# A change to a kernel

A Trainium2 kernel in raw Bass. Each change is traced through the code before it is run; then its result is given, and at the end why.

## The inputs

From the reference program:

~~~python
kernel_name = 'mk_cond_resid_d4_seqx_r8_717b29'
~~~

The reference program's inputs, by name, type and shape:

~~~text
x: float32 [32, 32, 512]
itok_B_0_15: int32 [32]
itok_B_0_2: int32 [32]
itok_B_3_7: int32 [32]
itok_Bx16_0_63: int32 [32, 16]
itok_B_207_1644: int32 [32]
L0_cond_weights: float32 [16, 32, 32]
L1_cond_W: float32 [512, 512]
L1_cond_lora_A: float32 [5, 512, 32]
L1_cond_lora_B_w: float32 [512, 32]
L2_cond_weight: float32 [8, 512, 512]
L3_cond_Wq: float32 [4096, 512]
L3_cond_Wk: float32 [1024, 512]
L3_cond_Wv: float32 [1024, 512]
L3_cond_Wo: float32 [512, 4096]
L3_cond_q_norm_w: float32 [128]
L3_cond_k_norm_w: float32 [128]
L3_cond_k_cache: float32 [64, 32, 8, 128]
L3_cond_v_cache: float32 [64, 32, 8, 128]
~~~

## The kernel

This version passes the check below. Parts that the changes do not touch are left out, as marked.

~~~python
from contextlib import ExitStack
import concourse.bass as bass
import numpy as np
from concourse import mybir
F32 = mybir.dt.float32
F32R = mybir.dt.float32r
I32 = mybir.dt.int32
ALU = mybir.AluOpType
ACT = mybir.ActivationFunctionType
AX_X = mybir.AxisListType.X
P = 128
BANK = 512
B, S, H = 32, 32, 512
TOK = B * S
TT = TOK // P
BT = P // S
KC = H // P
NS0 = 16
NL, R = 5, 32
LR = NL * R
NE = 8
D, HQ, HK = 128, 32, 8
REP = HQ // HK
QW = REP * D
WE = QW + 2 * D
QK = QW + D
PAGES, PS, NPP = 64, 32, 16
L = NPP * PS
KEYS = L + S
NCH = L // P
PPT = P // PS
ST = REP * S + S
THETA, EPS = 10000.0, 1e-6
SCALE = float(1.0 / np.sqrt(D))
HALF = D // 2
MASKED = 1e30
MAGIC = 1.5 * 2.0**23
TWO_PI_HI = 6.28125
TWO_PI_LO = float(2.0 * np.pi - TWO_PI_HI)
PI_IN = float(np.nextafter(np.float32(np.pi), np.float32(0.0)))
def f32(ap):
    return ap.bitcast(F32)
class Bench:
    def __init__(self, nc, ctx, prefix):
        self.nc, self.ctx, self.prefix = nc, ctx, prefix
    def sb(self, name, shape, dt=F32):
        return self.ctx.enter_context(self.nc.sbuf_tensor(f"{self.prefix}_{name}", shape, dt))
    def psum(self, name, shape):
        return self.ctx.enter_context(self.nc.psum_tensor(f"{self.prefix}_{name}", shape, F32))
    def sem(self, name):
        return self.ctx.enter_context(self.nc.semaphore(f"{self.prefix}_{name}"))
def three_pass(pe, out, w_hi, w_lo, x_hi, x_lo, first, last):
    pe.matmul(out, w_lo, x_hi, start=first, stop=False)
    pe.matmul(out, w_hi, x_lo, start=False, stop=False)
    return pe.matmul(out, w_hi, x_hi, start=False, stop=last)
def stage_rope(nc, inp, tabs):
    with ExitStack() as ctx:
        m = Bench(nc, ctx, "rope")
# ... lines 59 to 79 left out
            def _(sp):
                sp.dma_start(inv[:], inp["rope_inv_freq"].partition_broadcast(P)).then_inc(landed, 16)
                sp.dma_start(w[:, 0, :], inp["L3_cond_q_norm_w"].partition_broadcast(P)).then_inc(landed, 16)
                sp.dma_start(w[:, 1, :], inp["L3_cond_k_norm_w"].partition_broadcast(P)).then_inc(landed, 16)
                sp.dma_start(len_i[:], inp["itok_B_207_1644"].partition_broadcast(P)).then_inc(landed, 16)
            @block.gpsimd
            def _(pool):
                nc.gpsimd.iota(pos_i[:], pattern=[[0, 1]], base=0, channel_multiplier=1).then_inc(iota_done, 1)
# ... lines 88 to 127 left out
            def _(act):
                act.wait_ge(angle, 1)
                nc.scalar.activation(sin[:], red[:], ACT.Sin).then_inc(trig, 1)
                act.wait_ge(angle, 2)
                nc.scalar.activation(cos[:], red[:], ACT.Sin).then_inc(trig, 1)
def stage_layers(nc, inp, ident, xT_hi, xT_lo, x3_d):
    with ExitStack() as ctx:
# ... lines 135 to 154 left out
        XM = BT * (P + S)
        x2m = m.sb("x2m", [P, 2, KC, XM])
        ps = [m.psum(f"ps{i}", [P, BANK]) for i in range(8)]
# ... lines 158 to 204 left out
            def _(sp):
                sp.dma_start(idx[:, 0, :], inp["itok_B_0_15"].rearrange("(a b) -> a b", a=1)).then_inc(idx_in, 16)
                sp.dma_start(idx[:, 1, :], inp["itok_B_3_7"].rearrange("(a b) -> a b", a=1)).then_inc(idx_in, 16)
                sp.dma_start(x[:], inp["x"].rearrange("(t b) c h -> (b c) t h", b=BT)).then_inc(x_in, 16)
                sp.dma_start(w1n[:], inp["L1_cond_W"].rearrange("(o p) i -> p o i", p=P)).then_inc(w1_in, 16)
                for l in range(NL):
                    sp.dma_start(a_n[:, :, l * R:(l + 1) * R],
                                 inp["L1_cond_lora_A"][l].rearrange("(k p) r -> p k r", p=P)).then_inc(small_in, 16)
                sp.dma_start(bw_n[:], inp["L1_cond_lora_B_w"].rearrange("(o p) r -> p o r", p=P)).then_inc(small_in, 16)
                sp.dma_start(lab_i[:], inp["itok_B_0_2"].partition_broadcast(P)).then_inc(small_in, 16)
                for e in range(NE):
                    if e >= 2:
                        sp.wait_ge(written, pos_of[("W2T", (e - 2) * KC + KC - 1)] + 1)
                    sp.dma_start(w2n[:, e % 2], inp["L2_cond_weight"][e].rearrange("(o p) i -> p o i", p=P)).then_inc(w2_in[e % 2], 16)
                for t in range(TT):
                    sp.wait_ge(x_new, 2 * TT + t + 1)
                    sp.dma_start(x3_d[t], x[:, t, :]).then_inc(x3_out, 16)
                sp.wait_ge(x3_out, 16 * TT)
            @block.gpsimd
            def _(pool):
                nc.gpsimd.memset(w0[:], 0.0).then_inc(w0_zero, 1)
                nc.gpsimd.memset(ident[:], 0.0).then_inc(ident_made, 1)
                pool.wait_ge(ident_made, 1)
                nc.gpsimd.affine_select(out=ident[:], in_=ident[:], compare_op=ALU.not_equal, fill=1.0, base=0,
                                        pattern=[[-1, P]], channel_multiplier=1).then_inc(ident_made, 1)
                nc.gpsimd.memset(x2m[:], 0.0).then_inc(x2m_zero, 1)
                nc.gpsimd.iota(lab_of[:], pattern=[[1, NL], [0, R]], base=0, channel_multiplier=0,
                               allow_small_or_imprecise_dtypes=True).then_inc(x2m_zero, 1)
# ... lines 233 to 306 left out
            def _(act):
                act.wait_ge(idx_in, 32)
                act.wait_ge(w0_zero, 1)
                for b in range(B):
                    s = act.value_load(idx[0:1, 0, b:b + 1], min_val=0, max_val=NS0 - 1)
                    t, r = b // BT, slice((b % BT) * S, (b % BT + 1) * S)
                    act.dma_start(w0[r, t, r], inp["L0_cond_weights"][bass.ds(s, 1)].rearrange("a c d -> (a c) d")).then_inc(w0_in, 16)
                for i, u in enumerate(uses):
                    bank, kind, j = ps[i % 8], *u
                    if u in split_no:
                        act.wait_ge(written, i + 1)
                        if kind == "W1T":
                            dst = w1_hi[:, j, :]
                            src = bank[:]
                        else:
                            if kind == "x3T" and j == 0:
                                act.wait_ge(x_new, 2 * TT)
                            dst = xT_hi[:, :, j * P:(j + 1) * P]
                            src = bank[:].rearrange("p (k t) -> p k t", k=KC)
                        act.activation(dst, src, ACT.Copy).then_inc(split_hi, 1)
                    elif kind == "BwT":
                        act.wait_ge(written, i + 1)
                        rows = P if j == 0 else R
                        act.activation(bw_t[0:rows, j, :], bank[0:rows, :], ACT.Copy).then_inc(bw_ready, 1)
                    elif kind == "W2T" and j % 2 == 0:
                        act.wait_ge(written, i + 1)
                        act.activation(w2t[:, j // KC, j % KC, :], bank[:], ACT.Copy).then_inc(w2_act, 1)
# ... lines 334 to 382 left out
                            dst = x2m[:, j % 2, k, :].rearrange("p (b c) -> p b c", c=P + S)[:, :, 0:S]
                            t = v.tensor_copy(dst, bank[:, k * P:(k + 1) * P].rearrange("p (b c) -> p b c", c=S))
                        t.then_inc(x2m_ready, 1)
def stage_project(nc, inp, ident, xT_hi, xT_lo, tabs, qk_d, v_d, kt_d):
    N = HK * TT
    with ExitStack() as ctx:
        m = Bench(nc, ctx, "prj")
# ... lines 390 to 403 left out
        qst = [m.sb(f"qst{i}", [P, BT, ST]) for i in range(2)]
        vst = [m.sb(f"vst{i}", [P, D]) for i in range(4)]
        ps = [m.psum(f"ps{i}", [P, 2 * BANK]) for i in range(2)]
# ... lines 407 to 423 left out
        q_staged = m.sem("q_staged")
        stage_free = m.sem("stage_free")
        kst_free = m.sem("kst_free")
        stored = m.sem("stored")
# ... lines 428 to 431 left out
        WJ = KC + 2
        UNROLL = 2 * TT
        def job_of(c, g, last_head):
            return WJ + c * (WJ + 2) + g - (WJ if last_head else 0)
        def loop(eng, body):
            last = HK // 2 - 1
            with eng.Fori(0, last) as it:
                for j in range(UNROLL):
                    body(it, j, False)
            for j in range(UNROLL):
                body(last, j, True)
        with nc.Block() as block:
            @block.sync
            def _(sp):
# ... lines 446 to 459 left out
                def body(it, j, tail):
                    n, c, t, slot = it * UNROLL + j, it * 2 + j // TT, j % TT, j // TT
                    if t == 0 and not tail:
                        sp.wait_ge(job_t, job_of(c, 0, False))
                        load_w(c + 2, slot)
                    sp.wait_ge(q_staged, n + 3)
                    dst = qk_d[t * BT:(t + 1) * BT, bass.ds(c, 1)].rearrange("b a d x -> d (b a) x")
                    sp.dma_start(dst, qst[j % 2][:]).then_inc(stored, 16)
                    sp.wait_ge(v_staged, n + 1)
                    sp.dma_start(v_d[t, :, bass.ds(c * D, D)], vst[j % 4][:]).then_inc(stored, 16)
                    sp.wait_ge(stored, (n + 1) * 32)
                    sp.sem_inc(stage_free, 1)
                    if t >= TT - 2:
                        u = t % 2
                        k = c * 2 + u
                        last_head = tail and slot == 1
                        sp.wait_ge(job_act, job_of(c, WJ + u, last_head) + 1)
                        sp.wait_ge(job_dve, job_of(c, WJ + u, last_head) + 1)
                        dst = kt_d[bass.ds(k * PPT, PPT)].rearrange("g d x -> d g x")
                        sp.dma_start(dst, kst[u][:].rearrange("p g h t -> p g (h t)")).then_inc(k_stored, 16)
                        if not last_head:
                            load_k(k + 2, u)
                        sp.wait_ge(k_stored, (k + 1) * 16)
                        sp.sem_inc(kst_free, 1)
# ... lines 484 to 512 left out
                def body(it, j, tail):
                    n, c, t, slot = it * UNROLL + j, it * 2 + j // TT, j % TT, j // TT
                    last_head = tail and slot == 1
                    if t >= WJ or not last_head:
                        pe.wait_ge(job_dve, job_of(c, t, last_head))
                        pe.wait_ge(job_act, job_of(c, t, last_head))
                        if t == 0:
                            pe.wait_ge(w_in[1 - slot], (it + 1 + slot) * 48)
                        if t < WJ:
                            weight_job(t, 1 - slot)
                        else:
                            pe.wait_ge(kn_in[t % 2], (c + 1) * 16)
                            cache_job(t % 2)
                    if not (tail and j >= UNROLL - 2):
                        pe.wait_ge(roped, n + 1)
                        pe.wait_ge(v_staged, n + 1)
                        multiply(j + 2)
                    pe.wait_ge(normed, n + 1)
                    pe.wait_ge(q_staged, n + 2)
                    for h in range(REP + 1):
                        o = pt[:, h * P:(h + 1) * P]
                        last = pe.transpose(o, qn[j % 2][:, h * P:(h + 1) * P], ident[:])
                    last.then_inc(turned, 1)
# ... lines 536 to 546 left out
            def _(act):
                act.sem_inc(q_staged, 2)
                for g in range(WJ):
                    hi, _, bank = split_of(g, 0)
                    act.wait_ge(job_t, g + 1)
                    act.activation(hi, bank, ACT.Copy).then_inc(job_act, 1)
                def squares(j, n):
                    act.wait_ge(mm_done, n + 1)
                    if not isinstance(n, int) or n >= 2:
                        act.wait_ge(reduced, n - 1)
                    act.activation(sq[j % 2][:, 0:QW], ps[j % 2][:, 0:QW], ACT.Square).then_inc(q_squared, 1)
                    act.wait_ge(k_roped, n + 1)
                    act.activation(sq[j % 2][:, QW:QK], ps[j % 2][:, QW:QK], ACT.Square).then_inc(squared, 1)
                    if not isinstance(n, int) or n >= 4:
                        act.wait_ge(stage_free, n - 1)
                    act.activation(vst[j % 4][:], ps[j % 2][:, QK:WE], ACT.Copy).then_inc(v_staged, 1)
                squares(0, 0)
                squares(1, 1)
                def body(it, j, tail):
                    n, c, t, slot = it * UNROLL + j, it * 2 + j // TT, j % TT, j // TT
                    last_head = tail and slot == 1
                    if t >= WJ or not last_head:
                        act.wait_ge(job_t, job_of(c, t, last_head) + 1)
                        if t < WJ:
                            hi, _, bank = split_of(t, 1 - slot)
                            act.activation(hi, bank, ACT.Copy).then_inc(job_act, 1)
                        else:
                            act.wait_ge(kst_free, c * 2 + t % 2 + 1)
                            dst, bank = keys_of(0, t % 2)
                            act.activation(dst, bank, ACT.Copy).then_inc(job_act, 1)
                    if not (tail and j >= UNROLL - 2):
                        squares(j + 2, n + 2)
                    act.wait_ge(turned, n + 1)
                    act.wait_ge(stage_free, n + 1)
                    q_src = pt[:, 0:QW].rearrange("p (h b t) -> p b h t", h=REP, b=BT)
                    k_src = pt[:, QW:QK].rearrange("p (b t) -> p b t", b=BT)
                    act.activation(qst[j % 2][:, :, 0:REP * S].rearrange("p b (h t) -> p b h t", h=REP), q_src, ACT.Copy)
                    act.activation(qst[j % 2][:, :, REP * S:ST], k_src, ACT.Copy).then_inc(q_staged, 1)
                loop(act, body)
            @block.vector
            def _(dve):
# ... lines 588 to 592 left out
                def rope(j, n):
# ... lines 594 to 607 left out
                    v.tensor_tensor(b[:, :, lo], q[:, :, hi], sn_q[:, t:t + 1, lo].broadcast_to([P, REP, HALF]), ALU.mult)
                    v.tensor_tensor(b[:, :, hi], q[:, :, lo], sn_q[:, t:t + 1, hi].broadcast_to([P, REP, HALF]), ALU.mult).then_inc(roped, 1)
                    dve.wait_ge(squared, n + 1)
                    v.tensor_reduce(ss[s][:], sq[s][:].rearrange("p (h d) -> p h d", h=REP + 1), AX_X, ALU.add).then_inc(reduced, 1)
                rope(0, 0)
                rope(1, 1)
                def body(it, j, tail):
                    n, c, t, slot = it * UNROLL + j, it * 2 + j // TT, j % TT, j // TT
                    last_head = tail and slot == 1
                    if t >= WJ or not last_head:
                        if t < WJ:
                            hi, lo, bank = split_of(t, 1 - slot)
                            dve.wait_ge(job_act, job_of(c, t, last_head) + 1)
                            v.tensor_tensor(lo, bank, f32(hi), ALU.subtract).then_inc(job_dve, 1)
                        else:
                            dve.wait_ge(job_t, job_of(c, t, last_head) + 1)
                            dve.wait_ge(kst_free, c * 2 + t % 2 + 1)
                            dst, bank = keys_of(1, t % 2)
                            v.tensor_copy(dst, bank).then_inc(job_dve, 1)
                    if not (tail and j >= UNROLL - 2):
                        rope(j + 2, n + 2)
                loop(dve, body)
            @block.gpsimd
            def _(pool):
                g = nc.gpsimd
                g.memset(power[:], -0.5)
                g.memset(floor[:], D * EPS).then_inc(pool_step, 1)
                pool.wait_ge(pool_step, 1)
                def body(it, j, tail):
                    n, s = it * UNROLL + j, j % 2
                    pool.wait_ge(roped, n + 1)
                    g.tensor_tensor(ta[s][:], ta[s][:], tb[s][:], ALU.add).then_inc(pool_step, 1)
                    pool.wait_ge(reduced, n + 1)
                    pool.wait_ge(q_staged, n + 1)
                    g.tensor_tensor(rs[s][:], ss[s][:], floor[:], ALU.add).then_inc(pool_step, 1)
                    pool.wait_ge(pool_step, n * 3 + 3)
                    g.tensor_tensor(rstd[s][:], rs[s][:], power[:], ALU.pow).then_inc(pool_step, 1)
                    pool.wait_ge(pool_step, n * 3 + 4)
                    r = rstd[s][:].rearrange("p (h a) -> p h a", a=1).broadcast_to([P, REP + 1, D])
                    rows = lambda x: x[s][:].rearrange("p (h d) -> p h d", h=REP + 1)
                    g.tensor_tensor(rows(qn), rows(ta), r, ALU.mult).then_inc(normed, 1)
                loop(pool, body)
def stage_attend(nc, inp, ident, qk_d, v_d, kt_d, o_d):
    GROUP = 4
    UNROLL = 2 * HK
    N = B * HK
    AHEAD = 3
    with ExitStack() as ctx:
        m = Bench(nc, ctx, "att")
        kT = [m.sb(f"kT{i}", [P, NPP, HK, PS]) for i in range(2)]
        vc = [m.sb(f"vc{i}", [P, NCH, HK * D]) for i in range(2)]
        qk = [m.sb(f"qk{i}", [P, HK, ST]) for i in range(2)]
        vn = [m.sb(f"vn{i}", [S, HK * D]) for i in range(2)]
        table = m.sb("table", [1, B * NPP], I32)
        len_i = m.sb("len_i", [P, B], I32)
        lens = m.sb("lens", [P, B])
        key_no = m.sb("key_no", [P, KEYS])
        mask = [m.sb(f"mask{i}", [P, KEYS]) for i in range(2)]
        neg = [m.sb(f"neg{i}", [P, KEYS]) for i in range(2)]
        nmax = [m.sb(f"nmax{i}", [P, 1]) for i in range(2)]
        prob = [m.sb(f"prob{i}", [P, KEYS]) for i in range(2)]
        total = [m.sb(f"total{i}", [P, 1]) for i in range(2)]
        inv = [m.sb(f"inv{i}", [P, 1]) for i in range(2)]
        pT = m.sb("pT", [P, NCH + 1, P])
        ost = [m.sb(f"ost{i}", [P, HK, P]) for i in range(2)]
        ps = [m.psum(f"ps{i}", [P, 2 * BANK]) for i in range(2)]
        pa = m.psum("pa", [P, BANK])
        pb = m.psum("pb", [P, BANK])
        po = [m.psum(f"po{i}", [P, BANK]) for i in range(2)]
        NA = 2
# ... lines 678 to 680 left out
        kq_in = [m.sem(f"kq_in{i}") for i in range(2)]
        v_in = [m.sem(f"v_in{i}") for i in range(2)]
        numbered = m.sem("numbered")
        masked = m.sem("masked")
        scored = m.sem("scored")
        maxed = m.sem("maxed")
        exped = m.sem("exped")
        inverted = m.sem("inverted")
# ... lines 689 to 693 left out
        o_staged = m.sem("o_staged")
        o_stored = m.sem("o_stored")
        ost_free = m.sem("ost_free")
        v_pages = inp["L3_cond_v_cache"].rearrange("g s h d -> g s (h d)")
        with nc.Block() as block:
            @block.sync
            def _(sp):
                sp.dma_start(table[:], inp["itok_Bx16_0_63"].rearrange("(a b) j -> a (b j)", a=1)).then_inc(table_in, 16)
                sp.dma_start(len_i[:], inp["itok_B_207_1644"].partition_broadcast(P)).then_inc(lens_in, 16)
                sp.wait_ge(table_in, 16)
                sp.sem_inc(ost_free, 2)
                def load(b, slot):
                    sp.dma_start(qk[slot][:], qk_d[bass.ds(b, 1)].rearrange("a h d x -> d (a h) x")).then_inc(kq_in[slot], 16)
                    for j in range(NPP):
                        g = sp.value_load(table[0:1, bass.ds(b * NPP + j, 1)], min_val=0, max_val=PAGES - 1)
                        sp.dma_start(kT[slot][:, j].rearrange("p h t -> p (h t)"),
                                     kt_d[bass.ds(g, 1)].rearrange("a d x -> (a d) x")).then_inc(kq_in[slot], 16)
                load(0, 0)
                load(1, 1)
                def body(it, tail):
                    for slot in range(2):
                        b = it * 2 + slot
                        if not tail:
                            sp.wait_ge(scored, b * HK + HK)
                            load(b + 2, slot)
                        sp.wait_ge(o_staged, (b + 1) * (HK // GROUP) + 2)
                        sp.dma_start(o_d[bass.ds(b, 1)].rearrange("a d x -> (a d) x"),
                                     ost[slot][:].rearrange("p h x -> p (h x)")).then_inc(o_stored, 16)
                        sp.wait_ge(o_stored, (b + 1) * 16)
                        sp.sem_inc(ost_free, 1)
                with sp.Fori(0, B // 2 - 1) as it:
                    body(it, False)
                body(B // 2 - 1, True)
            @block.gpsimd
            def _(pool):
                g = nc.gpsimd
                g.iota(key_no[:, 0:L], pattern=[[1, L]], base=0, channel_multiplier=0,
                       allow_small_or_imprecise_dtypes=True).then_inc(numbered, 1)
                g.memset(key_no[:, L:KEYS], -1.0).then_inc(numbered, 1)
                pool.wait_ge(table_in, 16)
                def load(b, slot):
                    pool.dma_start(vn[slot][:], v_d[bass.ds(b, 1)].rearrange("a s c -> (a s) c")).then_inc(v_in[slot], 16)
                    for j in range(NPP):
                        page = pool.value_load(table[0:1, bass.ds(b * NPP + j, 1)], min_val=0, max_val=PAGES - 1)
                        r = slice(j % PPT * PS, (j % PPT + 1) * PS)
                        pool.dma_start(vc[slot][r, j // PPT, :], v_pages[bass.ds(page, 1)].rearrange("a s c -> (a s) c")).then_inc(v_in[slot], 16)
                load(0, 0)
                load(1, 1)
                with pool.Fori(0, B // 2 - 1) as it:
                    for slot in range(2):
                        b = it * 2 + slot
                        pool.wait_ge(valued, b * HK + HK)
                        load(b + 2, slot)
            @block.tensor
            def _(pe):
                def scores(j, it=None):
                    s, h = j // HK % 2, j % HK
                    q = qk[s][:, h, 0:P]
                    pe.matmul(ps[j % 2][:, 0:L], q, kT[s][:, :, h, :], start=True, stop=True)
                    pe.matmul(ps[j % 2][:, L:KEYS], q, qk[s][:, h, P:ST], start=True, stop=True).then_inc(scored, 1)
                def turn(j):
                    p = prob[j % 2]
                    for c in range(NCH):
                        o = pa[:, c * P:(c + 1) * P] if c < NA else pb[:, (c - NA) * P:(c - NA + 1) * P]
                        pe.transpose(o, p[:, c * P:(c + 1) * P], ident[:])
                    pe.transpose(pb[0:S, (NCH - NA) * P:(NCH - NA + 1) * P], p[:, L:KEYS], ident[:]).then_inc(turned, 1)
                def values(j):
                    s, h = j // HK % 2, j % HK
                    cols = slice(h * D, (h + 1) * D)
                    o = po[j // GROUP % 2][:, j % GROUP * P:(j % GROUP + 1) * P]
                    for c in range(NCH):
                        pe.matmul(o, vc[s][:, c, cols], pT[:, c, :], start=(c == 0), stop=False)
                    pe.matmul(o, vn[s][:, cols], pT[0:S, NCH, :], start=False, stop=True).then_inc(valued, 1)
                pe.wait_ge(kq_in[0], 16 * (NPP + 1))
                scores(0)
                scores(1)
                pe.wait_ge(normed, 1)
                turn(0)
                pe.wait_ge(maxed, 1)
                scores(2)
                def body(it, j, tail):
                    n = it * UNROLL + j
                    b = it * 2 + j // HK
                    pe.wait_ge(out_a, n + 1)
                    pe.wait_ge(out_b, n + 1)
                    if j % GROUP == 0:
                        pe.wait_ge(o_staged, it * (UNROLL // GROUP) + j // GROUP + 1)
                    if j % HK == 0:
                        pe.wait_ge(v_in[j // HK], (it + 1) * 16 * (NPP + 1))
                    values(j)
                    if not (tail and j + 1 >= UNROLL):
                        pe.wait_ge(normed, n + 2)
                        turn(j + 1)
                    if not (tail and j + AHEAD >= UNROLL):
                        pe.wait_ge(maxed, n + 2)
                        if (j + AHEAD) % HK == 0:
                            pe.wait_ge(kq_in[(j + AHEAD) // HK % 2], (it + (j + AHEAD) // UNROLL + 1) * 16 * (NPP + 1))
                        scores(j + AHEAD)
                with pe.Fori(0, B // 2 - 1) as it:
                    for j in range(UNROLL):
                        body(it, j, False)
                for j in range(UNROLL):
                    body(B // 2 - 1, j, True)
            @block.vector
            def _(dve):
                v = nc.vector
                dve.wait_ge(lens_in, 16)
                v.tensor_copy(lens[:], len_i[:]).then_inc(lens_ready, 1)
                def smallest(j):
                    v.tensor_tensor_reduce(neg[j % 2][:], mask[j // HK % 2][:], ps[j % 2][:, 0:KEYS], 1.0, 3.0e38,
                                           ALU.add, ALU.min, nmax[j % 2][:]).then_inc(maxed, 1)
                def make_mask(b, slot):
                    v.tensor_scalar(mask[slot][:], key_no[:], lens[:, bass.ds(b, 1)], MASKED, ALU.is_ge, ALU.mult).then_inc(masked, 1)
                def normalize(j, n, more, b=None, slot=None):
                    if more:
                        dve.wait_ge(scored, n + 2)
                        if b is not None:
                            dve.wait_ge(maxed, n + 1)
                            make_mask(b, slot)
                            dve.wait_ge(masked, b + 1)
                    dve.wait_ge(exped, n + 1)
                    v.reciprocal(inv[j % 2][:], total[j % 2][:]).then_inc(inverted, 1)
                    if more:
                        smallest(j + 1)
                    dve.wait_ge(inverted, n + 1)
                    v.tensor_scalar(prob[j % 2][:], prob[j % 2][:], inv[j % 2][:, 0:1], None, ALU.mult).then_inc(normed, 1)
                dve.wait_ge(numbered, 2)
                dve.wait_ge(lens_ready, 1)
                make_mask(0, 0)
                dve.wait_ge(masked, 1)
                dve.wait_ge(scored, 1)
                smallest(0)
                normalize(0, 0, True)
                def body(it, j, tail):
                    n = it * UNROLL + j
                    dve.wait_ge(turned, n + 1)
                    v.tensor_copy(pT[:, 0:NA, :], pa[:, 0:NA * P].rearrange("p (c q) -> p c q", c=NA)).then_inc(out_a, 1)
                    if not (tail and j + 1 >= UNROLL):
                        more = not (tail and j + 2 >= UNROLL)
                        if more and (j + 2) % HK == 0:
                            normalize(j + 1, n + 1, True, it * 2 + (j + 2) // HK, (j + 2) // HK % 2)
                        else:
                            normalize(j + 1, n + 1, more)
                with dve.Fori(0, B // 2 - 1) as it:
                    for j in range(UNROLL):
                        body(it, j, False)
                for j in range(UNROLL):
                    body(B // 2 - 1, j, True)
            @block.scalar
            def _(act):
                act.sem_inc(o_staged, 2)
                def exps(j, n):
                    act.wait_ge(maxed, n + 1)
                    act.activation(prob[j % 2][:], neg[j % 2][:], ACT.Exp, bias=nmax[j % 2][:, 0:1], scale=-1.0,
                                   accum_out=total[j % 2][:]).then_inc(exped, 1)
                exps(0, 0)
                exps(1, 1)
                def body(it, j, tail):
                    n = it * UNROLL + j
                    act.wait_ge(turned, n + 1)
                    act.activation(pT[:, NA:NCH, :], pb[:, 0:(NCH - NA) * P].rearrange("p (c q) -> p c q", q=P), ACT.Copy)
                    act.activation(pT[0:S, NCH, :], pb[0:S, (NCH - NA) * P:(NCH - NA + 1) * P], ACT.Copy).then_inc(out_b, 1)
                    if not (tail and j + 2 >= UNROLL):
                        exps(j + 2, n + 2)
                    if j % GROUP == GROUP - 1:
                        g = j // GROUP
                        act.wait_ge(valued, n + 1)
                        if g % 2 == 0:
                            act.wait_ge(ost_free, it * 2 + j // HK + 1)
                        act.activation(ost[j // HK][:, g % 2 * GROUP:(g % 2 + 1) * GROUP, :],
                                       po[g % 2][:].rearrange("p (h q) -> p h q", h=GROUP), ACT.Copy).then_inc(o_staged, 1)
                with act.Fori(0, B // 2 - 1) as it:
                    for j in range(UNROLL):
                        body(it, j, False)
                for j in range(UNROLL):
                    body(B // 2 - 1, j, True)
def stage_output(nc, inp, ident, o_d, x3_d, out_d):
    CH = HQ * D // P
    Q = 4
    CQ = CH // Q
    UNROLL = 2 * Q
    SL = 8
    CS = CH // SL
    with ExitStack() as ctx:
# ... lines 878 to 887 left out
        py = [m.psum(f"py{i}", [P, BANK]) for i in range(2)]
# ... lines 889 to 898 left out
        stored = [m.sem(f"stored{i}") for i in range(2)]
        with nc.Block() as block:
            @block.sync
            def _(sp):
                def load_w(s):
                    src = inp["L3_cond_Wo"][:, s * CS * P:(s + 1) * CS * P].rearrange("(o p) e -> p o e", p=P)
                    sp.dma_start(wn[s % 2][:], src).then_inc(w_in[s % 2], 16)
                def load_o(it, i):
                    t, q, s = it * 2 + i // Q, i % Q, i % 2
                    src = o_d[bass.ds(t * BT, BT), :, q * CQ * S:(q + 1) * CQ * S].rearrange("b d x -> d b x")
                    sp.dma_start(o_n[s][:], src).then_inc(o_in[s], 16)
                    if q == 0:
                        x = x3_d[bass.ds(t, 1)].rearrange("a p h -> (a p) h")
                        sp.dma_start(x3[i // Q % 2][:], x).then_inc(x3_in[i // Q % 2], 16)
                for s in range(SL):
                    if s >= 2:
                        sp.wait_ge(w_turned, (s - 1) * CS)
                    load_w(s)
                load_o(0, 0)
                load_o(0, 1)
                def store(t, s):
                    sp.wait_ge(summed, t + 1)
                    sp.dma_start(out_d[bass.ds(t, 1)].rearrange("a p h -> (a p) h"), y[s][:]).then_inc(stored[s], 16)
                def body(it, i, first, tail):
                    u = it * UNROLL + i
                    if not (tail and i + 2 >= UNROLL):
                        sp.wait_ge(o_lo_done, u + 1)
                        if (i + 2) % Q == 0 and not (first and i + 2 == Q):
                            sp.wait_ge(summed, it * 2 + (i + 2) // Q - 1)
                        load_o(it, i + 2)
                    if i % Q == 1 and not (first and i == 1):
                        store(it * 2 + i // Q - 1, (i // Q + 1) % 2)
                for i in range(UNROLL):
                    body(0, i, True, False)
                with sp.Fori(1, TT // 2 - 1) as it:
                    for i in range(UNROLL):
                        body(it, i, False, False)
                for i in range(UNROLL):
                    body(TT // 2 - 1, i, False, True)
                store(TT - 1, (TT - 1) % 2)
                for s in range(2):
                    sp.wait_ge(stored[s], 16 * (TT // 2))
            @block.tensor
            def _(pe):
                for c in range(CH):
                    s = c // CS
                    if c % CS == 0:
                        pe.wait_ge(w_in[s % 2], 16 * (s // 2 + 1))
                    if c >= 4:
                        pe.wait_ge(w_lo, c - 3)
                    for o in range(KC):
                        t = pe.transpose(pw[c % 4][:, o * P:(o + 1) * P], wn[s % 2][:, o, c % CS * P:(c % CS + 1) * P], ident[:])
                    t.then_inc(w_turned, 1)
                pe.wait_ge(w_lo, CH)
                def body(it, i, tail):
                    u, q = it * UNROLL + i, i % Q
                    pe.wait_ge(o_lo_done, u + 1)
                    if q == 0 and not (isinstance(it, int) and it == 0):
                        pe.wait_ge(summed, it * 2 + i // Q - 1)
                    for c in range(CQ):
                        w = q * CQ + c
                        last = three_pass(pe, py[i // Q][:], o_hi[i % 2][:, c, :], o_lo[i % 2][:, c, :], wt_hi[:, w, :],
                                          wt_lo[:, w, :], w == 0, w == CH - 1)
                    last.then_inc(unit_done, 1)
                for i in range(UNROLL):
                    body(0, i, False)
                with pe.Fori(1, TT // 2) as it:
                    for i in range(UNROLL):
                        body(it, i, False)
            @block.scalar
            def _(act):
                for c in range(CH):
                    act.wait_ge(w_turned, c + 1)
                    act.activation(wt_hi[:, c, :], pw[c % 4][:], ACT.Copy).then_inc(w_hi, 1)
                def body(it, i):
                    u = it * UNROLL + i
                    act.wait_ge(o_in[i % 2], (it * (UNROLL // 2) + i // 2 + 1) * 16)
                    if not isinstance(u, int) or u >= 2:
                        act.wait_ge(unit_done, u - 1)
                    src = o_n[i % 2][:].rearrange("p b (c t) -> p c b t", c=CQ)
                    dst = o_hi[i % 2][:].rearrange("p c (b t) -> p c b t", b=BT)
                    act.activation(dst, src, ACT.Copy).then_inc(o_hi_done, 1)
                for i in range(UNROLL):
                    body(0, i)
                with act.Fori(1, TT // 2) as it:
                    for i in range(UNROLL):
                        body(it, i)
            @block.vector
            def _(dve):
                v = nc.vector
                for c in range(CH):
                    dve.wait_ge(w_hi, c + 1)
                    v.tensor_tensor(wt_lo[:, c, :], pw[c % 4][:], f32(wt_hi[:, c, :]), ALU.subtract).then_inc(w_lo, 1)
                def add(t, s, round_of, first):
                    dve.wait_ge(unit_done, t * Q + Q)
                    dve.wait_ge(x3_in[s], (round_of + 1) * 16)
                    if not first:
                        dve.wait_ge(stored[s], round_of * 16)
                    v.tensor_tensor(y[s][:], x3[s][:], py[s][:], ALU.add).then_inc(summed, 1)
                def body(it, i, peeled):
                    u = it * UNROLL + i
                    dve.wait_ge(o_hi_done, u + 1)
                    src = o_n[i % 2][:].rearrange("p b (c t) -> p c b t", c=CQ)
                    dst = o_lo[i % 2][:].rearrange("p c (b t) -> p c b t", b=BT)
                    hi = f32(o_hi[i % 2][:]).rearrange("p c (b t) -> p c b t", b=BT)
                    v.tensor_tensor(dst, src, hi, ALU.subtract).then_inc(o_lo_done, 1)
                    if i == 1 and not peeled:
                        add(it * 2 - 1, 1, it - 1, isinstance(it, int))
                    if i == Q + 1:
                        add(it * 2, 0, it, peeled)
                for i in range(UNROLL):
                    body(0, i, True)
                for i in range(UNROLL):
                    body(1, i, False)
                with dve.Fori(2, TT // 2) as it:
                    for i in range(UNROLL):
                        body(it, i, False)
                add(TT - 1, 1, TT // 2 - 1, False)
def program(nc, inp, out):
    x3_d = nc.dram_tensor("x3_scratch", [TT, P, H], F32).ap()
    qk_d = nc.dram_tensor("qk_scratch", [B, HK, D, ST], F32).ap()
    v_d = nc.dram_tensor("v_scratch", [TT, P, HK * D], F32).ap()
    kt_d = nc.dram_tensor("kt_scratch", [PAGES, D, HK * PS], F32).ap()
    o_d = nc.dram_tensor("o_scratch", [B, D, HK * P], F32).ap()
    with ExitStack() as ctx:
        ident = ctx.enter_context(nc.sbuf_tensor("ident", [P, P], F32))
        with ExitStack() as early:
            xT_hi = early.enter_context(nc.sbuf_tensor("xT_hi", [P, KC, TOK], F32R))
            xT_lo = early.enter_context(nc.sbuf_tensor("xT_lo", [P, KC, TOK], F32R))
            stage_layers(nc, inp, ident, xT_hi, xT_lo, x3_d)
            tabs = [early.enter_context(nc.sbuf_tensor(f"tab{i}", [P, TT, D], F32)) for i in range(4)]
            stage_rope(nc, inp, tabs)
            stage_project(nc, inp, ident, xT_hi, xT_lo, tabs, qk_d, v_d, kt_d)
        v_rows = v_d.rearrange("t (b s) c -> (t b) s c", s=S)
        stage_attend(nc, inp, ident, qk_d, v_rows, kt_d, o_d)
        stage_output(nc, inp, ident, o_d, x3_d, out.rearrange("(t b) s h -> t (b s) h", b=BT))
INPUTS = ["x", "itok_B_0_15", "itok_B_0_2", "itok_B_3_7", "itok_Bx16_0_63", "itok_B_207_1644", "L0_cond_weights",
          "L1_cond_W", "L1_cond_lora_A", "L1_cond_lora_B_w", "L2_cond_weight", "L3_cond_Wq", "L3_cond_Wk", "L3_cond_Wv",
          "L3_cond_Wo", "L3_cond_q_norm_w", "L3_cond_k_norm_w", "L3_cond_k_cache", "L3_cond_v_cache"]
def inverse_frequencies():
    return (np.float32(1.0) / np.power(np.float32(THETA), np.arange(0, D, 2, dtype=np.float32) / np.float32(D))).astype(np.float32)
def kernel(**inputs):
# ... lines 1041 to 1044 left out
    for name in INPUTS + ["rope_inv_freq"]:
        a = inverse_frequencies() if name == "rope_inv_freq" else np.ascontiguousarray(inputs[name])
        arrays[f"in_{name}"] = a
        args[name] = nc.dram_tensor(f"in_{name}", a.shape, mybir.dt.from_np(a.dtype), kind="ExternalInput").ap()
    out = nc.dram_tensor("out", [B, S, H], F32, kind="ExternalOutput").ap()
# ... lines 1050 to 1052 left out
~~~

## The check

Each version is built for the chip and then run in the instruction-level simulator with its race detector on. The run must end, and the outputs must be finite and agree with the reference within bounds. A version can fail by a data race, a semaphore race, a deadlock, NaN or inf, wrong values, a read of memory that it has not written, or a refusal by the build. The simulator fills memory that was never written with NaN and refuses most reads of bytes that still belong to an earlier tile.

## Change 1, to the kernel above

~~~diff
--- before.py
+++ after.py
@@ -29,7 +29,8 @@
 KEYS = L + S
 NCH = L // P
 PPT = P // PS
-ST = REP * S + S
+QS = REP * S
+ST = QS + S
 THETA, EPS = 10000.0, 1e-6
 SCALE = float(1.0 / np.sqrt(D))
 HALF = D // 2
@@ -383,7 +384,7 @@
                             dst = x2m[:, j % 2, k, :].rearrange("p (b c) -> p b c", c=P + S)[:, :, 0:S]
                             t = v.tensor_copy(dst, bank[:, k * P:(k + 1) * P].rearrange("p (b c) -> p b c", c=S))
                         t.then_inc(x2m_ready, 1)
-def stage_project(nc, inp, ident, xT_hi, xT_lo, tabs, qk_d, v_d, kt_d):
+def stage_project(nc, inp, ident, xT_hi, xT_lo, tabs, q_d, k_d, v_d, kt_d):
     N = HK * TT
     with ExitStack() as ctx:
         m = Bench(nc, ctx, "prj")
@@ -463,11 +464,14 @@
                         sp.wait_ge(job_t, job_of(c, 0, False))
                         load_w(c + 2, slot)
                     sp.wait_ge(q_staged, n + 3)
-                    dst = qk_d[t * BT:(t + 1) * BT, bass.ds(c, 1)].rearrange("b a d x -> d (b a) x")
-                    sp.dma_start(dst, qst[j % 2][:]).then_inc(stored, 16)
+                    tile = slice(t * BT, (t + 1) * BT)
+                    sp.dma_start(q_d[tile, bass.ds(c, 1)].rearrange("b a d x -> d (b a) x"),
+                                 qst[j % 2][:, :, 0:QS]).then_inc(stored, 16)
+                    sp.dma_start(k_d[tile, :, bass.ds(c * S, S)].rearrange("b d x -> d b x"),
+                                 qst[j % 2][:, :, QS:ST]).then_inc(stored, 16)
                     sp.wait_ge(v_staged, n + 1)
                     sp.dma_start(v_d[t, :, bass.ds(c * D, D)], vst[j % 4][:]).then_inc(stored, 16)
-                    sp.wait_ge(stored, (n + 1) * 32)
+                    sp.wait_ge(stored, (n + 1) * 48)
                     sp.sem_inc(stage_free, 1)
                     if t >= TT - 2:
                         u = t % 2
@@ -580,8 +584,8 @@
                     act.wait_ge(stage_free, n + 1)
                     q_src = pt[:, 0:QW].rearrange("p (h b t) -> p b h t", h=REP, b=BT)
                     k_src = pt[:, QW:QK].rearrange("p (b t) -> p b t", b=BT)
-                    act.activation(qst[j % 2][:, :, 0:REP * S].rearrange("p b (h t) -> p b h t", h=REP), q_src, ACT.Copy)
-                    act.activation(qst[j % 2][:, :, REP * S:ST], k_src, ACT.Copy).then_inc(q_staged, 1)
+                    act.activation(qst[j % 2][:, :, 0:QS].rearrange("p b (h t) -> p b h t", h=REP), q_src, ACT.Copy)
+                    act.activation(qst[j % 2][:, :, QS:ST], k_src, ACT.Copy).then_inc(q_staged, 1)
                 loop(act, body)
             @block.vector
             def _(dve):
@@ -647,30 +651,34 @@
                     rows = lambda x: x[s][:].rearrange("p (h d) -> p h d", h=REP + 1)
                     g.tensor_tensor(rows(qn), rows(ta), r, ALU.mult).then_inc(normed, 1)
                 loop(pool, body)
-def stage_attend(nc, inp, ident, qk_d, v_d, kt_d, o_d):
+def stage_attend(nc, inp, ident, q_d, k_d, v_d, kt_d, o_d):
     GROUP = 4
     UNROLL = 2 * HK
     N = B * HK
     AHEAD = 3
     with ExitStack() as ctx:
         m = Bench(nc, ctx, "att")
-        kT = [m.sb(f"kT{i}", [P, NPP, HK, PS]) for i in range(2)]
+        PG = NPP + 1
+        PA = (PG + 1) // 2
+        KA, KB = PA * PS, (PG - PA) * PS
+        PAD = 2 * KA
+        kT = [m.sb(f"kT{i}", [P, PG, HK, PS]) for i in range(2)]
         vc = [m.sb(f"vc{i}", [P, NCH, HK * D]) for i in range(2)]
-        qk = [m.sb(f"qk{i}", [P, HK, ST]) for i in range(2)]
+        q = [m.sb(f"q{i}", [P, HK, QS]) for i in range(2)]
         vn = [m.sb(f"vn{i}", [S, HK * D]) for i in range(2)]
         table = m.sb("table", [1, B * NPP], I32)
         len_i = m.sb("len_i", [P, B], I32)
         lens = m.sb("lens", [P, B])
-        key_no = m.sb("key_no", [P, KEYS])
-        mask = [m.sb(f"mask{i}", [P, KEYS]) for i in range(2)]
-        neg = [m.sb(f"neg{i}", [P, KEYS]) for i in range(2)]
+        key_no = m.sb("key_no", [P, PAD])
+        mask = [m.sb(f"mask{i}", [P, PAD]) for i in range(2)]
+        neg = [m.sb(f"neg{i}", [P, PAD]) for i in range(2)]
         nmax = [m.sb(f"nmax{i}", [P, 1]) for i in range(2)]
         prob = [m.sb(f"prob{i}", [P, KEYS]) for i in range(2)]
         total = [m.sb(f"total{i}", [P, 1]) for i in range(2)]
         inv = [m.sb(f"inv{i}", [P, 1]) for i in range(2)]
         pT = m.sb("pT", [P, NCH + 1, P])
         ost = [m.sb(f"ost{i}", [P, HK, P]) for i in range(2)]
-        ps = [m.psum(f"ps{i}", [P, 2 * BANK]) for i in range(2)]
+        ps = [m.psum(f"ps{i}", [P, 2, BANK]) for i in range(2)]
         pa = m.psum("pa", [P, BANK])
         pb = m.psum("pb", [P, BANK])
         po = [m.psum(f"po{i}", [P, BANK]) for i in range(2)]
@@ -681,7 +689,9 @@
         kq_in = [m.sem(f"kq_in{i}") for i in range(2)]
         v_in = [m.sem(f"v_in{i}") for i in range(2)]
         numbered = m.sem("numbered")
+        padded = m.sem("padded")
         masked = m.sem("masked")
+        may_reduce = m.sem("may_reduce")
         scored = m.sem("scored")
         maxed = m.sem("maxed")
         exped = m.sem("exped")
@@ -694,6 +704,9 @@
         o_staged = m.sem("o_staged")
         o_stored = m.sem("o_stored")
         ost_free = m.sem("ost_free")
+        def pages_of(b, engine):
+            return nc.values_load_multi_w_load_instructions(table[0:1, bass.ds(b * NPP, NPP)], engines=[engine],
+                                                            min_val=0, max_val=PAGES - 1)[1]
         v_pages = inp["L3_cond_v_cache"].rearrange("g s h d -> g s (h d)")
         with nc.Block() as block:
             @block.sync
@@ -703,9 +716,10 @@
                 sp.wait_ge(table_in, 16)
                 sp.sem_inc(ost_free, 2)
                 def load(b, slot):
-                    sp.dma_start(qk[slot][:], qk_d[bass.ds(b, 1)].rearrange("a h d x -> d (a h) x")).then_inc(kq_in[slot], 16)
-                    for j in range(NPP):
-                        g = sp.value_load(table[0:1, bass.ds(b * NPP + j, 1)], min_val=0, max_val=PAGES - 1)
+                    sp.dma_start(q[slot][:], q_d[bass.ds(b, 1)].rearrange("a h d x -> d (a h) x")).then_inc(kq_in[slot], 16)
+                    sp.dma_start(kT[slot][:, NPP].rearrange("p h t -> p (h t)"),
+                                 k_d[bass.ds(b, 1)].rearrange("a d x -> (a d) x")).then_inc(kq_in[slot], 16)
+                    for j, g in enumerate(pages_of(b, mybir.EngineType.SP)):
                         sp.dma_start(kT[slot][:, j].rearrange("p h t -> p (h t)"),
                                      kt_d[bass.ds(g, 1)].rearrange("a d x -> (a d) x")).then_inc(kq_in[slot], 16)
                 load(0, 0)
@@ -730,11 +744,11 @@
                 g.iota(key_no[:, 0:L], pattern=[[1, L]], base=0, channel_multiplier=0,
                        allow_small_or_imprecise_dtypes=True).then_inc(numbered, 1)
                 g.memset(key_no[:, L:KEYS], -1.0).then_inc(numbered, 1)
+                g.memset(key_no[:, KEYS:PAD], MASKED).then_inc(numbered, 1)
                 pool.wait_ge(table_in, 16)
                 def load(b, slot):
                     pool.dma_start(vn[slot][:], v_d[bass.ds(b, 1)].rearrange("a s c -> (a s) c")).then_inc(v_in[slot], 16)
-                    for j in range(NPP):
-                        page = pool.value_load(table[0:1, bass.ds(b * NPP + j, 1)], min_val=0, max_val=PAGES - 1)
+                    for j, page in enumerate(pages_of(b, mybir.EngineType.Pool)):
                         r = slice(j % PPT * PS, (j % PPT + 1) * PS)
                         pool.dma_start(vc[slot][r, j // PPT, :], v_pages[bass.ds(page, 1)].rearrange("a s c -> (a s) c")).then_inc(v_in[slot], 16)
                 load(0, 0)
@@ -748,9 +762,8 @@
             def _(pe):
                 def scores(j, it=None):
                     s, h = j // HK % 2, j % HK
-                    q = qk[s][:, h, 0:P]
-                    pe.matmul(ps[j % 2][:, 0:L], q, kT[s][:, :, h, :], start=True, stop=True)
-                    pe.matmul(ps[j % 2][:, L:KEYS], q, qk[s][:, h, P:ST], start=True, stop=True).then_inc(scored, 1)
+                    pe.matmul(ps[j % 2][:, 0, 0:KA], q[s][:, h, :], kT[s][:, 0:PA, h, :], start=True, stop=True)
+                    pe.matmul(ps[j % 2][:, 1, 0:KB], q[s][:, h, :], kT[s][:, PA:PG, h, :], start=True, stop=True).then_inc(scored, 1)
                 def turn(j):
                     p = prob[j % 2]
                     for c in range(NCH):
@@ -764,7 +777,8 @@
                     for c in range(NCH):
                         pe.matmul(o, vc[s][:, c, cols], pT[:, c, :], start=(c == 0), stop=False)
                     pe.matmul(o, vn[s][:, cols], pT[0:S, NCH, :], start=False, stop=True).then_inc(valued, 1)
-                pe.wait_ge(kq_in[0], 16 * (NPP + 1))
+                pe.wait_ge(padded, 2)
+                pe.wait_ge(kq_in[0], 16 * (PG + 1))
                 scores(0)
                 scores(1)
                 pe.wait_ge(normed, 1)
@@ -779,7 +793,7 @@
                     if j % GROUP == 0:
                         pe.wait_ge(o_staged, it * (UNROLL // GROUP) + j // GROUP + 1)
                     if j % HK == 0:
-                        pe.wait_ge(v_in[j // HK], (it + 1) * 16 * (NPP + 1))
+                        pe.wait_ge(v_in[j // HK], (it + 1) * 16 * PG)
                     values(j)
                     if not (tail and j + 1 >= UNROLL):
                         pe.wait_ge(normed, n + 2)
@@ -787,7 +801,7 @@
                     if not (tail and j + AHEAD >= UNROLL):
                         pe.wait_ge(maxed, n + 2)
                         if (j + AHEAD) % HK == 0:
-                            pe.wait_ge(kq_in[(j + AHEAD) // HK % 2], (it + (j + AHEAD) // UNROLL + 1) * 16 * (NPP + 1))
+                            pe.wait_ge(kq_in[(j + AHEAD) // HK % 2], (it + (j + AHEAD) // UNROLL + 1) * 16 * (PG + 1))
                         scores(j + AHEAD)
                 with pe.Fori(0, B // 2 - 1) as it:
                     for j in range(UNROLL):
@@ -797,43 +811,46 @@
             @block.vector
             def _(dve):
                 v = nc.vector
+                for i in range(2):
+                    v.memset(ps[i][:, 1, KB:KA], 0.0).then_inc(padded, 1)
                 dve.wait_ge(lens_in, 16)
                 v.tensor_copy(lens[:], len_i[:]).then_inc(lens_ready, 1)
                 def smallest(j):
-                    v.tensor_tensor_reduce(neg[j % 2][:], mask[j // HK % 2][:], ps[j % 2][:, 0:KEYS], 1.0, 3.0e38,
+                    halves = [a.rearrange("p (a k) -> p a k", a=2) for a in (neg[j % 2][:], mask[j // HK % 2][:])]
+                    v.tensor_tensor_reduce(halves[0], halves[1], ps[j % 2][:, :, 0:KA], 1.0, 3.0e38,
                                            ALU.add, ALU.min, nmax[j % 2][:]).then_inc(maxed, 1)
                 def make_mask(b, slot):
                     v.tensor_scalar(mask[slot][:], key_no[:], lens[:, bass.ds(b, 1)], MASKED, ALU.is_ge, ALU.mult).then_inc(masked, 1)
-                def normalize(j, n, more, b=None, slot=None):
-                    if more:
-                        dve.wait_ge(scored, n + 2)
-                        if b is not None:
-                            dve.wait_ge(maxed, n + 1)
-                            make_mask(b, slot)
-                            dve.wait_ge(masked, b + 1)
+                def minimum(j, n, b):
+                    dve.wait_ge(scored, n + 1)
+                    if j % HK == 0:
+                        dve.wait_ge(masked, b + 1)
+                    dve.sem_inc(may_reduce, 1)
+                    smallest(j)
+                def normalize(j, n):
                     dve.wait_ge(exped, n + 1)
                     v.reciprocal(inv[j % 2][:], total[j % 2][:]).then_inc(inverted, 1)
-                    if more:
-                        smallest(j + 1)
                     dve.wait_ge(inverted, n + 1)
                     v.tensor_scalar(prob[j % 2][:], prob[j % 2][:], inv[j % 2][:, 0:1], None, ALU.mult).then_inc(normed, 1)
-                dve.wait_ge(numbered, 2)
+                dve.wait_ge(padded, 2)
+                dve.wait_ge(numbered, 3)
                 dve.wait_ge(lens_ready, 1)
                 make_mask(0, 0)
-                dve.wait_ge(masked, 1)
-                dve.wait_ge(scored, 1)
-                smallest(0)
-                normalize(0, 0, True)
+                make_mask(1, 1)
+                minimum(0, 0, 0)
+                minimum(1, 1, 0)
+                normalize(0, 0)
                 def body(it, j, tail):
                     n = it * UNROLL + j
                     dve.wait_ge(turned, n + 1)
                     v.tensor_copy(pT[:, 0:NA, :], pa[:, 0:NA * P].rearrange("p (c q) -> p c q", c=NA)).then_inc(out_a, 1)
                     if not (tail and j + 1 >= UNROLL):
-                        more = not (tail and j + 2 >= UNROLL)
-                        if more and (j + 2) % HK == 0:
-                            normalize(j + 1, n + 1, True, it * 2 + (j + 2) // HK, (j + 2) // HK % 2)
-                        else:
-                            normalize(j + 1, n + 1, more)
+                        normalize(j + 1, n + 1)
+                    if not (tail and j + 2 >= UNROLL):
+                        minimum(j + 2, n + 2, it * 2 + (j + 2) // HK)
+                    if not tail and j % HK == HK - 2:
+                        dve.wait_ge(maxed, n + 2)
+                        make_mask(it * 2 + 2 + j // HK, j // HK)
                 with dve.Fori(0, B // 2 - 1) as it:
                     for j in range(UNROLL):
                         body(it, j, False)
@@ -844,7 +861,7 @@
                 act.sem_inc(o_staged, 2)
                 def exps(j, n):
                     act.wait_ge(maxed, n + 1)
-                    act.activation(prob[j % 2][:], neg[j % 2][:], ACT.Exp, bias=nmax[j % 2][:, 0:1], scale=-1.0,
+                    act.activation(prob[j % 2][:], neg[j % 2][:, 0:KEYS], ACT.Exp, bias=nmax[j % 2][:, 0:1], scale=-1.0,
                                    accum_out=total[j % 2][:]).then_inc(exped, 1)
                 exps(0, 0)
                 exps(1, 1)
@@ -1016,7 +1033,8 @@
                 add(TT - 1, 1, TT // 2 - 1, False)
 def program(nc, inp, out):
     x3_d = nc.dram_tensor("x3_scratch", [TT, P, H], F32).ap()
-    qk_d = nc.dram_tensor("qk_scratch", [B, HK, D, ST], F32).ap()
+    q_d = nc.dram_tensor("q_scratch", [B, HK, D, QS], F32).ap()
+    k_d = nc.dram_tensor("k_scratch", [B, D, HK * S], F32).ap()
     v_d = nc.dram_tensor("v_scratch", [TT, P, HK * D], F32).ap()
     kt_d = nc.dram_tensor("kt_scratch", [PAGES, D, HK * PS], F32).ap()
     o_d = nc.dram_tensor("o_scratch", [B, D, HK * P], F32).ap()
@@ -1028,9 +1046,9 @@
             stage_layers(nc, inp, ident, xT_hi, xT_lo, x3_d)
             tabs = [early.enter_context(nc.sbuf_tensor(f"tab{i}", [P, TT, D], F32)) for i in range(4)]
             stage_rope(nc, inp, tabs)
-            stage_project(nc, inp, ident, xT_hi, xT_lo, tabs, qk_d, v_d, kt_d)
+            stage_project(nc, inp, ident, xT_hi, xT_lo, tabs, q_d, k_d, v_d, kt_d)
         v_rows = v_d.rearrange("t (b s) c -> (t b) s c", s=S)
-        stage_attend(nc, inp, ident, qk_d, v_rows, kt_d, o_d)
+        stage_attend(nc, inp, ident, q_d, k_d, v_rows, kt_d, o_d)
         stage_output(nc, inp, ident, o_d, x3_d, out.rearrange("(t b) s h -> t (b s) h", b=BT))
 INPUTS = ["x", "itok_B_0_15", "itok_B_0_2", "itok_B_3_7", "itok_Bx16_0_63", "itok_B_207_1644", "L0_cond_weights",
           "L1_cond_W", "L1_cond_lora_A", "L1_cond_lora_B_w", "L2_cond_weight", "L3_cond_Wq", "L3_cond_Wk", "L3_cond_Wv",
~~~

### Trace

1. Hunks in order.
- `QS` = 128, `ST` = 160 as before.
- `stage_project`: `qk_d` becomes `q_d`, `k_d`; three stores per step on `stored`, count 48; `QS` in the `qst` slices.
- `stage_attend` tiles: PG = 17, PA = 9, KA = 288, KB = 256, PAD = 576; `kT` gains page 16; `q` replaces `qk`; `key_no`, `mask`, `neg` widen; `ps` becomes [P, 2, 512].
- New semaphores `padded`, `may_reduce`; helper `pages_of`.
- SP `load`: 18 DMAs on `kq_in`.
- Pool: third `numbered` increment, on a new memset; `pages_of`.
- PE: `scores` writes two banks; waits on `padded`, `kq_in`, `v_in`.
- DVE: PSUM pad memsets, `smallest` on halves, `minimum` split from `normalize`, masks moved.
- ACT: `exps` reads `neg[:, 0:KEYS]`.
- `program`: new DRAM tensors.

2. Project stores. Does 48 match? Step n issues three DMAs of 16, then `sp.wait_ge(stored, (n + 1) * 48)`: 48 at n=0, 3072 at n=63. No later store is issued before that wait, so only the full total meets it. The `k_d` destination is [128, 4, 32], as is `qst[:, :, 128:160]`. Columns c·32 with c up to 7 fill all 256 columns, in the order (h t) that `kT[slot][:, NPP]` expects.

3. Load counts. SP issues q, new keys and 16 pages: 18 × 16 = 288 = `16 * (PG + 1)`. Pool issues 17: `16 * PG` = 272, the old value. The reload of slot s follows `sp.wait_ge(scored, b * HK + HK)`, raised by the last matmul that reads `q` and `kT` for batch b. The Trainium skill, "PSUM — Partial Sum Buffer", states that matmuls complete in program order, so that increment covers the earlier ones. `pages_of` follows `wait_ge(table_in, 16)` on both engines and reads up to index 31·16+15 = 511. What `values_load_multi_w_load_instructions` needs in registers, the Trainium skill does not say; this stays an open risk at build.

4. Score layout. Bank 0 holds pages 0–8, keys 0–287. Bank 1 holds pages 9–16: keys 288–511 and the 32 new keys, flat positions 288–543. Flat 544–575 are `ps[i][:, 1, 256:288]`, zeroed by the memset, with `key_no` = MASKED there. The mask adds 1e30, so the pad never wins the minimum, and `exps` stops at 544. `start=True` clears bits and not data, and no matmul names columns 256–287 of bank 1, so the zeros persist. Each output fits one bank. PE waits `padded` ≥ 2 before `scores(0)`, and DVE waits for it before its reads. PSUM stays at 4+1+1+2 = 8 banks.

5. SBUF. `kT` grows by 2 KiB, `q` shrinks by 2 KiB against `qk`, and five tiles grow by 128 B each. The growth is small.

6. Masks. `make_mask(0, 0)` and `make_mask(1, 1)` give `masked` = 2. At j=6, `make_mask(it*2+2, 0)` overwrites `mask[0]`. Its last reader is `smallest` of head n+1 = 7, done at `maxed` = 8 = n+2, which is the wait. At j=14 the last reader of `mask[1]` is head 15, `maxed` = 16. The `minimum(8, ...)` issued just before reads the other slot. Readers: j=14, it=0 calls `minimum(16, 16, 2)` and waits `masked` ≥ 3, supplied at j=6. The last mask is b=31 at it=14. These counts close.

7. Prologue and deadlock. `minimum(0)`, `minimum(1)` need `scored` 1, 2, given freely. `normalize(0, 0)` needs `exped` 1, from `maxed` 1. Body n: `normalize(n+1)` needs `exped` ≥ n+2; ACT issues `exps(n+1)` in body n−1 behind `maxed` ≥ n+2, raised in DVE body n−1. `minimum(n+2)` needs `scored` ≥ n+3; PE issues that in body n−1 behind `maxed` ≥ n+1 and `turn(n)`. `turn(n+1)` needs `normed` ≥ n+2, raised before `minimum` in DVE body n. Every arrow points to an earlier trip, so no cycle forms.

8. Reuse of `ps`. `scores(n+3)` overwrites `ps[(n+1) % 2]`, read by `smallest(n+1)`. `pe.wait_ge(maxed, n + 2)` is that completion. The prologue's `scores(2)` waits `maxed` ≥ 1.

9. Reuse of `neg`, `nmax`. `smallest(n+2)` overwrites `neg[n % 2]` and `nmax[n % 2]`, read by `exps(n)` on ACT. In the same body `normalize(n+1)` has waited `exped` ≥ n+2, which covers it. Against the previous DVE writer `smallest(n)`, the chain `maxed` → `exps(n)` → `exped` gives the order.

10. Reuse of `total`, `inv`, `prob`. `exps(n+2)` writes `total[n % 2]` and `prob[n % 2]`. It stands behind `act.wait_ge(turned, n + 1)`; `turn(n)` waited `normed` ≥ n+1, and that multiply waited `inverted`, so the reciprocal's read of `total` and PE's read of `prob` are both finished. In the prologue `exps(1, 1)` touches fresh slot 1. `reciprocal` for head n+1 overwrites `inv`, read by the multiply of head n−1; `dve.wait_ge(turned, n + 1)` implies `normed` ≥ n+1, which covers head n−1. Read after write on `inv` is held by `dve.wait_ge(inverted, n + 1)`.

11. `may_reduce`. `dve.sem_inc(may_reduce, 1)` runs 256 times and no printed line waits on it. It signals nothing, so no wait can be met wrongly. The left-out lines 689–693 lie among the semaphore declarations and are not guessed at. Larger counts already occur on `stored`.

12. Waits removed with the old `normalize`: `scored` n+2 and `masked` b+1 reappear in `minimum`; `maxed` n+1 reappears before `make_mask` as n+2. The prologue's `masked` ≥ 1 comes through `j % HK == 0` at j=0. `minimum(1, 1, 0)` reads `mask[0]` behind that same wait.

13. Tail. it=15: j=6 calls `minimum(8, 248, 31)`, which waits `masked` ≥ 32, the final total. The last `minimum` is at j=13, head 255, `scored` ≥ 256; PE's last `scores` is at j=12. `normalize` ends at j=14 with head 255. `exps` ends at j=13 with `maxed` ≥ 256.

14. Legality. The memset into PSUM is fp32 on VectorE. `smallest` has one PSUM tensor input, now three-dimensional, [128, 2, 288] with a step of 512 elements inside the row of `ps`, whose row is 1024 elements. All three operands share the shape. Whether the builder accepts three-dimensional operands for `tensor_tensor_reduce`, the Trainium skill does not say. Pool's memsets write disjoint ranges of `key_no`, and DVE waits for the full 3.

15. Weighing. No printed line yields a race, a deadlock, an unwritten read or a wrong index. The riskiest new access is `smallest` reading the pad of bank 1, closed by `v.memset(ps[i][:, 1, KB:KA], 0.0)` with both waits on `padded` ≥ 2. Next is the early `make_mask`, closed by `dve.wait_ge(maxed, n + 2)`. What remains is builder behaviour on `pages_of` and the strided reduce, which the printed lines cannot decide. The version should pass.

Verdict before the run: it passes the check (chance of passing: 77 in 100).

### Result

The version passed the check.

## Why change 1 passed

A near version failed with a data race:

~~~text
PsumBankConflict: PSUM bank conflict (core 0): PE WRITE(att_ps0) and the earlier DVE WRITE(att_ps0) both use PSUM bank 1, partitions 0-31, and nothing orders them: the earlier instruction is DVE instruction #737 and engine PE is only synchronized with DVE instructions through #735.
Prior Instruction I-9038 : DVE Memset out=[dt.float32@att_ps0_set+768:[[1024, 128], [1, 32]]] mode=Const constant=0  update:S[att_padded]++1
[cut]
~~~

From that version to this one:

~~~diff
--- before.py
+++ after.py
@@ -778,4 +778,5 @@
                         pe.matmul(o, vc[s][:, c, cols], pT[:, c, :], start=(c == 0), stop=False)
                     pe.matmul(o, vn[s][:, cols], pT[0:S, NCH, :], start=False, stop=True).then_inc(valued, 1)
+                pe.wait_ge(padded, 2)
                 pe.wait_ge(kq_in[0], 16 * (PG + 1))
                 scores(0)
@@ -811,4 +812,6 @@
             def _(dve):
                 v = nc.vector
+                for i in range(2):
+                    v.memset(ps[i][:, 1, KB:KA], 0.0).then_inc(padded, 1)
                 dve.wait_ge(lens_in, 16)
                 v.tensor_copy(lens[:], len_i[:]).then_inc(lens_ready, 1)
@@ -830,6 +833,4 @@
                     dve.wait_ge(inverted, n + 1)
                     v.tensor_scalar(prob[j % 2][:], prob[j % 2][:], inv[j % 2][:, 0:1], None, ALU.mult).then_inc(normed, 1)
-                for i in range(2):
-                    v.memset(ps[i][:, 1, KB:KA], 0.0).then_inc(padded, 1)
                 dve.wait_ge(padded, 2)
                 dve.wait_ge(numbered, 3)
~~~

The change puts two writers into bank 1 of each `ps[i]`: VectorE zeroes columns 256–287 with `v.memset(ps[i][:, 1, KB:KA], 0.0)`, and `scores` writes columns 0–255 with a matmul. The columns are disjoint, which does not help. The Trainium skill, "PSUM — Partial Sum Buffer", states that two engines on one bank and quadrant at once collide even at different addresses, that the run ends with status 1004, and that a colliding VectorE write is mostly dropped. The rule is to guard by bank.

`pe.wait_ge(padded, 2)` is that guard. Each of the two memsets carries its own increment, so 2 means both have completed before `scores(0)`.

The near version lacked this wait; only `dve.wait_ge(padded, 2)` existed. Its message names the pair: a PE write and memset I-9038 on `att_ps0`, bank 1, at offset 768 = 512 + 256, 32 elements wide. The PE write is likely the second matmul of `scores(0)`, whose only wait there was on `kq_in[0]`. The message and the skill page agree.

Moving the memsets ahead of `dve.wait_ge(lens_in, 16)` likely only shortens the PE wait; each hunk alone was not run. The earlier passing kernel had no memset into `ps`, so it needed no such wait.

The trace in hindsight. Step 4 decided it: it found both waits on `padded` ≥ 2. Steps 4 and 15 treated the pad mainly as a read to be initialised and never named the bank conflict between memset and matmul, which is what the PE wait prevents. One sentence of step 7 is false as written: not every arrow points to an earlier trip, since `turn(j + 1)` in PE body n waits on `normed` ≥ n+2 from DVE body n. No cycle forms all the same, because that `normalize` waits on other engines only for work of body n−1. The other steps hold. The result settles the two open doubts for the build and the simulator: `pages_of` (step 3) and the three-dimensional `tensor_tensor_reduce` operands (step 14) were accepted; a chip run was not made. Step 11 rested in part on left-out semaphore declarations.

To carry over. When a change adds a VectorE or ScalarE write into a PSUM bank and quadrant that matmuls write afterwards, even at other columns, check that TensorE is ordered after that write's completion before the first of those matmuls. A wait on the writing engine alone orders nothing for TensorE.
